# Raw five-engine kernel for four residual-layernorm graph layers: four graphs in flight, split float32r adjacency products, folded weights and loop-carried semaphore counts

A Trainium2 kernel in raw Bass, reviewed for correctness before it was run.

## The reference

~~~python
import numpy as np
import jax
import jax.numpy as jnp
def _softmax(x, axis=-1):
    return jax.nn.softmax(x, axis=axis)
def _gelu(x):
    return jax.nn.gelu(x, approximate=True)
def _silu(x):
    return jax.nn.silu(x)
def _sigmoid(x):
    return jax.nn.sigmoid(x)
def _layernorm(x, axis=-1, eps=1e-05):
    m = jnp.mean(x, axis=axis, keepdims=True)
    v = jnp.var(x, axis=axis, keepdims=True)
    return (x - m) / jnp.sqrt(v + eps)
def _scatter_add(tgt, idx, src, axis=0):
    return tgt.at[idx].add(src)
def _segment_sum(src, seg, n):
    return jax.ops.segment_sum(src, seg, n)
kernel_name = 'mk_adj_resnorm_d4_adj_r2_fe28ea'
def setup_inputs(seed: int=0):
    np.random.seed(seed)
    _w = jnp.asarray
    def _rec_inputs():
        import jax
        import jax.numpy as jnp
        _gk = jax.random.key(seed)
        x = -0.0005207 + 1.001 * jax.random.normal(jax.random.fold_in(_gk, 1), (16, 512, 64), jnp.float32)
        _w = (1.0 + jnp.arange(512, dtype=jnp.float32)) ** (-0.5)
        _w = _w / _w.mean()
        _pij = jnp.clip(0.03125 * _w[:, None] * _w[None, :], 0.0, 1.0)
        _a = jax.random.uniform(jax.random.fold_in(_gk, 2), (16, 512, 512)) < _pij
        _a = jnp.logical_or(_a, jnp.eye(512, dtype=bool))
        _af = _a.astype(jnp.float32)
        _af = _af * jax.random.uniform(jax.random.fold_in(_gk, 3), (16, 512, 512), jnp.float32, 0.05, 1)
        adj = _af
        return (x, adj)
    x, adj = _rec_inputs()
    def _L0_gnn_setup():
        import jax, jax.numpy as jnp
        import numpy as np
        key = jax.random.key(seed)
        k1, k2 = jax.random.split(key)
        B, N, D = (8, 2048, 64)
        x = jax.random.normal(k1, (B, N, D), dtype=jnp.float32)
        A = jax.random.uniform(k2, (B, N, N), dtype=jnp.float32)
        return {'x': x, 'A': A}
    _L0_gnn_all = _L0_gnn_setup()
    _L0_gnn_in = {k: v for k, v in _L0_gnn_all.items() if k in ()}
    del _L0_gnn_all
    def _L1_gnn_setup():
        import jax, jax.numpy as jnp
        import numpy as np
        B, N, F_IN, F_OUT = (32, 1024, 64, 64)
        key = jax.random.key(seed)
        k1, k2, k3 = jax.random.split(key, 3)
        vertices = jax.random.normal(k1, (B, N, F_IN), dtype=jnp.float32)
        g_mat = jax.random.uniform(k2, (B, N, N), dtype=jnp.float32)
        W = jax.random.normal(k3, (F_OUT, F_IN), dtype=jnp.float32) * (1.0 / np.sqrt(F_IN))
        return {'vertices': vertices, 'g_mat': g_mat, 'W': W}
    _L1_gnn_all = _L1_gnn_setup()
    _L1_gnn_in = {k: v for k, v in _L1_gnn_all.items() if k in ('W',)}
    del _L1_gnn_all
    def _L2_gnn_setup():
        import jax, jax.numpy as jnp
        import numpy as np
        K_ORDERS = 4
        def _cheb_forward(inputs, graph, weight, bias):
            B, N, C = inputs.shape
            eye = jnp.eye(N, dtype=graph.dtype)
            d = jnp.sum(graph, axis=-1) ** (-0.5)
            L = eye[None] - d[:, :, None] * graph * d[:, None, :]
            polys = [jnp.broadcast_to(eye, (B, N, N)), L]
            for _ in range(2, K_ORDERS):
                polys.append(2.0 * jnp.matmul(L, polys[-1]) - polys[-2])
            mul_L = jnp.stack(polys[:K_ORDERS], axis=0)
            prop = jnp.einsum('kbnm,bmc->kbnc', mul_L, inputs)
            out = jnp.einsum('kbnc,kcd->bnd', prop, weight[:, 0])
            return out + bias
        key = jax.random.key(seed)
        k1, k2, k3 = jax.random.split(key, 3)
        B, N, C, D = (8, 512, 64, 64)
        inputs = jax.random.normal(k1, (B, N, C), dtype=jnp.float32)
        graph = jax.random.uniform(k2, (B, N, N), dtype=jnp.float32)
        weight = jax.random.normal(k3, (K_ORDERS, 1, C, D), dtype=jnp.float32) * (2.0 / (C + D)) ** 0.5
        bias = jnp.zeros((1, 1, D), dtype=jnp.float32)
        return {'inputs': inputs, 'graph': graph, 'weight': weight, 'bias': bias}
    _L2_gnn_all = _L2_gnn_setup()
    _L2_gnn_in = {k: v for k, v in _L2_gnn_all.items() if k in ('weight', 'bias')}
    del _L2_gnn_all
    def _L3_gnn_setup():
        import jax, jax.numpy as jnp
        import numpy as np
        B, L, F = (8, 2048, 64)
        key = jax.random.key(seed)
        k1, k2, k3, k4 = jax.random.split(key, 4)
        text = jax.random.normal(k1, (B, L, F), dtype=jnp.float32)
        adj = jax.random.uniform(k2, (B, L, L), dtype=jnp.float32)
        weight = jax.random.normal(k3, (F, F), dtype=jnp.float32) * (1.0 / np.sqrt(F))
        bias = jax.random.normal(k4, (F,), dtype=jnp.float32) * 0.01
        return {'text': text, 'adj': adj, 'weight': weight, 'bias': bias}
    _L3_gnn_all = _L3_gnn_setup()
    _L3_gnn_in = {k: v for k, v in _L3_gnn_all.items() if k in ('weight', 'bias')}
    del _L3_gnn_all
    return {'x': x, 'adj': adj, 'L1_gnn_W': _L1_gnn_in['W'], 'L2_gnn_weight': _L2_gnn_in['weight'], 'L2_gnn_bias': _L2_gnn_in['bias'], 'L3_gnn_weight': _L3_gnn_in['weight'], 'L3_gnn_bias': _L3_gnn_in['bias']}
def reference(x, adj, L1_gnn_W, L2_gnn_weight, L2_gnn_bias, L3_gnn_weight, L3_gnn_bias):
    import jax
    import jax.numpy as jnp
    def _L0_gnn_ref(x, A):
        import jax, jax.numpy as jnp
        import numpy as np
        deg = jnp.clip(jnp.sum(A, axis=2, keepdims=True), 1.0, None)
        A_norm = A / deg
        messages = jnp.matmul(A_norm, x)
        return messages
    def _L1_gnn_ref(vertices, g_mat, W):
        import jax, jax.numpy as jnp
        import numpy as np
        B, N, F_IN, F_OUT = (32, 1024, 64, 64)
        agg = jnp.einsum('bnm,bmf->bnf', g_mat, vertices)
        out = jnp.einsum('bnf,of->bno', agg, W)
        return out
    def _L2_gnn_ref(inputs, graph, weight, bias):
        import jax, jax.numpy as jnp
        import numpy as np
        K_ORDERS = 4
        def _cheb_forward(inputs, graph, weight, bias):
            B, N, C = inputs.shape
            eye = jnp.eye(N, dtype=graph.dtype)
            d = jnp.sum(graph, axis=-1) ** (-0.5)
            L = eye[None] - d[:, :, None] * graph * d[:, None, :]
            polys = [jnp.broadcast_to(eye, (B, N, N)), L]
            for _ in range(2, K_ORDERS):
                polys.append(2.0 * jnp.matmul(L, polys[-1]) - polys[-2])
            mul_L = jnp.stack(polys[:K_ORDERS], axis=0)
            prop = jnp.einsum('kbnm,bmc->kbnc', mul_L, inputs)
            out = jnp.einsum('kbnc,kcd->bnd', prop, weight[:, 0])
            return out + bias
        return _cheb_forward(inputs, graph, weight, bias)
    def _L3_gnn_ref(text, adj, weight, bias):
        import jax, jax.numpy as jnp
        import numpy as np
        B, L, F = (8, 2048, 64)
        hidden = jnp.einsum('blf,fo->blo', text, weight)
        out = jnp.einsum('bij,bjo->bio', adj, hidden)
        return out + bias
    x = _layernorm(x + _L0_gnn_ref(x, adj), axis=-1)
    x = _layernorm(x + _L1_gnn_ref(x, adj, L1_gnn_W), axis=-1)
    x = _layernorm(x + _L2_gnn_ref(x, adj, L2_gnn_weight, L2_gnn_bias), axis=-1)
    x = _layernorm(x + _L3_gnn_ref(x, adj, L3_gnn_weight, L3_gnn_bias), axis=-1)
    return x
_drawn_inputs = setup_inputs
def setup_inputs(seed=0):
    import zlib
    import numpy as np
    out = dict(_drawn_inputs(seed))
    spreads = {'L2_gnn_bias': (0.0, 0.1)}
    factors = {'L3_gnn_bias': 8.0}
    for name, (base, spread) in spreads.items():
        noise = np.random.default_rng([zlib.crc32(name.encode()), seed]).standard_normal(out[name].shape)
        drawn = base * np.exp(spread * noise) if base else spread * noise
        out[name] = jnp.asarray(drawn.astype(out[name].dtype))
    for name, factor in factors.items():
        out[name] = (out[name] * factor).astype(out[name].dtype)
    return out
~~~

## The kernel

A first version; none has passed the check yet.

The kernel runs all four graph layers for sixteen graphs in four groups of four, keeping each transposed adjacency in SBUF as a float32r high part plus a float32r remainder. Each propagation is one stationary [hi|lo] feature block against both adjacency parts, and a small fp32 matmul then folds the two halves together and applies the layer weight. The Chebyshev layer is rewritten as three propagations that accumulate in one PSUM bank per graph, with the order-zero term added through a transposed x/d. Means are removed by centring x, the weights and the biases once, while the next group's adjacency is transposed and summed during the current group.

~~~python
import concourse.bass as bass
from concourse import mybir
from contextlib import ExitStack
F32 = mybir.dt.float32
F32R = mybir.dt.float32r
BF16 = mybir.dt.bfloat16
ALU = mybir.AluOpType
ACT = mybir.ActivationFunctionType
AX = mybir.AxisListType
SLOTS = 4
EPS = 1e-5
MEAN, LINEAR, CHEB0, XT, CHEB1, CHEB2, CONV = range(7)
STAGES = 7
NORMS = {MEAN: 0, LINEAR: 1, CHEB2: 2, CONV: 3}
OPERANDS = {MEAN: 0, LINEAR: 1, CHEB0: 2, CHEB1: 3, CHEB2: 4, CONV: 5}
FEEDS = {MEAN: LINEAR, LINEAR: CHEB0, CHEB0: CHEB1, CHEB1: CHEB2, CHEB2: CONV}
PARTS = {MEAN: 0, CHEB0: 1, CHEB1: 2, CHEB2: 3}
JOB_STAGES = (MEAN, LINEAR, CHEB0, CHEB1)
def resnorm_kernel(nc, x, adj, w1, w2, b2, w3, b3, out):
    graphs, nodes, feat = x.shape
    P = 128
    tiles = nodes // P
    jobs = SLOTS * tiles
    groups = graphs // SLOTS
    steps = STAGES * SLOTS
    wide = 2 * feat
    assert wide == P and graphs % SLOTS == 0
    a_view = adj.rearrange("b (t p) m -> b p t m", p=P)
    x_view = x.rearrange("b (t p) f -> b p t f", p=P)
    out_view = out.rearrange("b (t p) f -> b p t f", p=P)
    ctx = ExitStack()
    with ctx:
        def sb(name, shape, dt=F32):
            return ctx.enter_context(nc.sbuf_tensor(name, shape, dt))
        def sem(name):
            return ctx.enter_context(nc.semaphore(name))
        a_rows = [sb(f"a_rows{g}", [P, tiles, nodes]) for g in range(SLOTS)]
        at_hi = sb("at_hi", [P, 2, SLOTS, tiles, nodes], F32R)
        at_lo = sb("at_lo", [P, 2, SLOTS, tiles, nodes], F32R)
        centred = [sb(f"centred{g}", [P, tiles, feat]) for g in range(SLOTS)]
        xf = [sb(f"xf{g}", [P, tiles, feat]) for g in range(SLOTS)]
        xb = [sb(f"xb{g}", [P, tiles, feat]) for g in range(SLOTS)]
        x_over_d = [sb(f"x_over_d{g}", [P, tiles, feat]) for g in range(SLOTS)]
        dx = [sb(f"dx{g}", [P, tiles, feat]) for g in range(SLOTS)]
        operand = [sb(f"operand{g}", [P, tiles, wide], F32R) for g in range(SLOTS)]
        y = [sb(f"y{r}", [P, tiles, feat]) for r in range(2)]
        part = sb("part", [P, tiles, feat])
        square = sb("square", [P, tiles, feat])
        pt_sb = [sb(f"pt_sb{r}", [P, nodes]) for r in range(2)]
        summed = sb("summed", [P, nodes], BF16)
        cols = SLOTS * tiles
        rowsum = sb("rowsum", [P, cols])
        clipped = sb("clipped", [P, cols])
        inv_deg = sb("inv_deg", [P, cols])
        inv_sum = sb("inv_sum", [P, cols])
        d = sb("d", [P, cols])
        inv_d = sb("inv_d", [P, cols])
        feat_sum = sb("feat_sum", [P, cols])
        variance = sb("variance", [P, cols])
        var_eps = sb("var_eps", [P, cols])
        rstd = sb("rstd", [P, cols])
        minus_half = sb("minus_half", [P, cols])
        eps = sb("eps", [P, cols])
        ident = sb("ident", [P, P])
        fold_m = {s: sb(f"fold_m{s}", [P, wide]) for s in OPERANDS}
        fold_v0 = sb("fold_v0", [P, wide])
        w1_rows = sb("w1_rows", [feat, wide])
        w2_sb = sb("w2_sb", [P, 4, feat])
        b2_sb = sb("b2_sb", [P, 1, feat])
        b3_sb = sb("b3_sb", [P, 1, feat])
        w_sum = sb("w_sum", [P, 8])
        w_tmp = sb("w_tmp", [P, 2, feat])
        pt = [ctx.enter_context(nc.psum_tensor(f"pt{r}", [P, nodes], F32)) for r in range(2)]
        turned = [ctx.enter_context(nc.psum_tensor(f"turned{r}", [P, nodes], F32)) for r in range(2)]
        folded = [ctx.enter_context(nc.psum_tensor(f"folded{g}", [P, tiles, wide], F32))
                  for g in range(SLOTS)]
        a_loaded = [sem(f"a_loaded{g}") for g in range(SLOTS)]
        x_loaded = [sem(f"x_loaded{g}") for g in range(SLOTS)]
        stored = [sem(f"stored{g}") for g in range(SLOTS)]
        weights_loaded = sem("weights_loaded")
        turned_done = sem("turned_done")
        product_done = sem("product_done")
        fold_done = sem("fold_done")
        w1_turned = sem("w1_turned")
        at_hi_done = sem("at_hi_done")
        rows_summed = sem("rows_summed")
        pt_copied = sem("pt_copied")
        squared = sem("squared")
        hi_done = sem("hi_done")
        at_lo_done = sem("at_lo_done")
        feat_summed = sem("feat_summed")
        centred_done = sem("centred_done")
        part_done = sem("part_done")
        y_done = sem("y_done")
        cheb_done = sem("cheb_done")
        variance_done = sem("variance_done")
        norm_done = sem("norm_done")
        dx_done = sem("dx_done")
        lo_done = sem("lo_done")
        clip_done = sem("clip_done")
        stats_done = sem("stats_done")
        setup_done = sem("setup_done")
        ident_started = sem("ident_started")
        ident_done = sem("ident_done")
        var_done = sem("var_done")
        rstd_done = sem("rstd_done")
        biased_done = sem("biased_done")
        over_d_done = sem("over_d_done")
        d_done = sem("d_done")
        inv_d_done = sem("inv_d_done")
        def step_count(i, s, g):
            return i * steps + s * SLOTS + g + 1
        def norm_count(i, s, g):
            return i * (len(NORMS) * SLOTS) + NORMS[s] * SLOTS + g + 1
        def operand_count(i, s, g):
            return i * (len(OPERANDS) * SLOTS) + OPERANDS[s] * SLOTS + g + 1
        def part_count(i, s, g):
            return i * (len(PARTS) * SLOTS) + PARTS[s] * SLOTS + g + 1
        def cheb_count(i, s, g):
            return i * (2 * SLOTS) + (s == CHEB1) * SLOTS + g + 1
        def biased_count(i, s, g):
            return i * (2 * SLOTS) + (s == CHEB2) * SLOTS + g + 1
        def slot_count(i, g):
            return i * SLOTS + g + 1
        def job_count(i, job):
            return i * jobs + job + 1
        def cols_of(t, g):
            return t[:, g * tiles:(g + 1) * tiles]
        def by_row(t, g):
            return cols_of(t, g).unsqueeze(2).broadcast_to([P, tiles, feat])
        def stage_slot(n):
            return n // SLOTS, n % SLOTS
        def job_at(n):
            s, g = stage_slot(n)
            if s not in JOB_STAGES:
                return None
            return JOB_STAGES.index(s) * SLOTS + g
        EYE_V = {CHEB0: 0, CHEB1: 1, CHEB2: 2}
        SETUP_STEPS = 25
        block = ctx.enter_context(nc.Block())
        @block.sync
        def _(sp):
            def load_a(p, g):
                sp.dma_start(a_rows[g][:, :, :], a_view[p * SLOTS + g]).then_inc(a_loaded[g], 16)
            def load_x(p, g):
                sp.dma_start(centred[g][:, :, :], x_view[p * SLOTS + g]).then_inc(x_loaded[g], 16)
            def reload_a(p):
                for g in range(SLOTS):
                    sp.wait_ge(turned_done, job_count(p - 1, g * tiles + tiles - 1))
                    sp.wait_ge(rows_summed, job_count(p - 1, g * tiles + tiles - 1))
                    load_a(p, g)
            def reload_x(p):
                for g in range(SLOTS):
                    sp.wait_ge(y_done, norm_count(p - 1, MEAN, g))
                    load_x(p, g)
            def store(i):
                for g in range(SLOTS):
                    sp.wait_ge(norm_done, norm_count(i, CONV, g))
                    sp.dma_start(out_view[i * SLOTS + g], xf[g][:, :, :]).then_inc(stored[g], 16)
            for g in range(SLOTS):
                load_a(0, g)
                load_x(0, g)
            reload_a(1)
            with sp.Fori(0, groups - 2) as i:
                reload_x(i + 1)
                reload_a(i + 2)
                store(i)
            reload_x(groups - 1)
            store(groups - 2)
            store(groups - 1)
            for g in range(SLOTS):
                sp.wait_ge(stored[g], 16 * groups)
        @block.tensor
        def _(pe):
            def turn(p, job):
                g, c = job // tiles, job % tiles
                if c == 0:
                    pe.wait_ge(a_loaded[g], 16 * p + 16)
                if not (isinstance(p, int) and p == 0 and job < 2):
                    pe.wait_ge(at_lo_done, job_count(p, job) - 2)
                for t in range(tiles):
                    last = nc.tensor.transpose(turned[job % 2][:, t * P:(t + 1) * P],
                                               a_rows[g][:, t, c * P:(c + 1) * P], ident[:, :])
                last.then_inc(turned_done, 1)
            def product(i, s, g):
                r = g % 2
                if s != MEAN or g >= 2:
                    pe.wait_ge(pt_copied, step_count(i, s, g) - 2)
                if s == XT:
                    pe.wait_ge(over_d_done, slot_count(i, g))
                    for u in range(tiles // 2):
                        last = nc.tensor.transpose(pt[r][:, u * P:(u + 1) * P],
                                                   x_over_d[g][:, 2 * u:2 * u + 2, :], ident[:, :])
                    last.then_inc(product_done, 1)
                    return
                if s == MEAN:
                    pe.wait_ge(at_lo_done, job_count(i, g * tiles + tiles - 1))
                pe.wait_ge(lo_done, operand_count(i, s, g))
                for c in range(tiles):
                    for a in (at_hi, at_lo):
                        last = nc.tensor.matmul(pt[r][:, :], operand[g][:, c, :], a[:, i % 2, g, c, :],
                                                start=(c == 0 and a is at_hi),
                                                stop=(c == tiles - 1 and a is at_lo))
                last.then_inc(product_done, 1)
            def fold(i, s, g):
                r = g % 2
                pe.wait_ge(pt_copied, step_count(i, s, g))
                if s == MEAN:
                    pe.wait_ge(y_done, i * (len(NORMS) * SLOTS))
                if s == XT:
                    pe.wait_ge(part_done, part_count(i, CHEB0, g))
                    for u in range(tiles // 2):
                        last = nc.tensor.matmul(folded[g][:, 2 * u:2 * u + 2, feat:wide],
                                                pt_sb[r][:, u * P:(u + 1) * P], fold_v0[:, :],
                                                start=False, stop=False, skip_group_check=True)
                    last.then_inc(fold_done, 1)
                    return
                for t in range(tiles):
                    last = nc.tensor.matmul(folded[g][:, t, :], pt_sb[r][:, t * P:(t + 1) * P],
                                            fold_m[s][:, :],
                                            start=(t == 0 and s not in (CHEB1, CHEB2)),
                                            stop=(t == tiles - 1), skip_group_check=True)
                last.then_inc(fold_done, 1)
            pe.wait_ge(ident_done, 1)
            pe.wait_ge(weights_loaded, 16 * 8)
            nc.tensor.transpose(pt[0][:, 0:feat], w1_rows[:, :], ident[0:feat, 0:feat]).then_inc(w1_turned, 1)
            for job in range(jobs):
                turn(0, job)
            pe.wait_ge(setup_done, SETUP_STEPS)
            def group(i, last_group):
                for n in range(steps):
                    s, g = stage_slot(n)
                    product(i, s, g)
                    if job_at(n) is not None and not last_group:
                        turn(i + 1, job_at(n))
                    if n > 0:
                        fold(i, *stage_slot(n - 1))
                fold(i, *stage_slot(steps - 1))
            with pe.Fori(0, groups - 1) as i:
                group(i, False)
            group(groups - 1, True)
        @block.scalar
        def _(act):
            act.dma_start(w1_rows[:, 0:feat], w1).then_inc(weights_loaded, 16)
            act.dma_start(w1_rows[:, feat:wide], w1).then_inc(weights_loaded, 16)
            for half in (0, feat):
                act.dma_start(w2_sb[half:half + feat, :, :],
                              w2.rearrange("k o c d -> c (k o) d")).then_inc(weights_loaded, 16)
                act.dma_start(fold_m[CONV][half:half + feat, 0:feat], w3).then_inc(weights_loaded, 16)
            act.dma_start(b2_sb[:, 0, :], b2[0, 0, :].partition_broadcast(P)).then_inc(weights_loaded, 16)
            act.dma_start(b3_sb[:, 0, :], b3.partition_broadcast(P)).then_inc(weights_loaded, 16)
            def turned_hi(p, job):
                g, c = job // tiles, job % tiles
                act.wait_ge(turned_done, job_count(p, job))
                nc.scalar.activation(at_hi[:, p % 2, g, c, :], turned[job % 2][:, :],
                                     ACT.Copy).then_inc(at_hi_done, 1)
            def sum_rows(p, job):
                g, t = job // tiles, job % tiles
                if t == 0:
                    act.wait_ge(a_loaded[g], 16 * p + 16)
                if g == 0 and t == 0:
                    act.wait_ge(stats_done, p)
                    act.wait_ge(inv_d_done, p)
                if not (isinstance(p, int) and p == 0 and job == 0):
                    act.wait_ge(rows_summed, job_count(p, job) - 1)
                nc.scalar.activation(summed[:, :], a_rows[g][:, t, :], ACT.Copy,
                                     accum_out=rowsum[:, job:job + 1]).then_inc(rows_summed, 1)
            def copy_pt(i, s, g):
                r = g % 2
                act.wait_ge(product_done, step_count(i, s, g))
                if s != MEAN or g >= 2:
                    act.wait_ge(fold_done, step_count(i, s, g) - 2)
                n = nodes if s != XT else tiles // 2 * P
                nc.scalar.activation(pt_sb[r][:, 0:n], pt[r][:, 0:n], ACT.Copy).then_inc(pt_copied, 1)
            def square_y(i, s, g):
                act.wait_ge(y_done, norm_count(i, s, g))
                if not (isinstance(i, int) and i == 0 and s == MEAN and g == 0):
                    act.wait_ge(variance_done, norm_count(i, s, g) - 1)
                nc.scalar.activation(square[:, :, :], y[g % 2][:, :, :], ACT.Square,
                                     scale=feat ** -0.5).then_inc(squared, 1)
            def hi_first(p, g):
                act.wait_ge(centred_done, slot_count(p, g))
                act.wait_ge(product_done, p * steps - SLOTS + g + 1 if not isinstance(p, int) or p else 0)
                nc.scalar.activation(operand[g][:, :, 0:feat], centred[g][:, :, :],
                                     ACT.Copy).then_inc(hi_done, 1)
            def hi(i, s, g):
                if s == LINEAR:
                    act.wait_ge(dx_done, slot_count(i, g))
                    src = dx[g]
                elif s in (CHEB0, CHEB1):
                    act.wait_ge(cheb_done, cheb_count(i, s, g))
                    src = xf[g]
                else:
                    act.wait_ge(norm_done, norm_count(i, s, g))
                    src = xf[g]
                act.wait_ge(product_done, step_count(i, s, g))
                nc.scalar.activation(operand[g][:, :, 0:feat], src[:, :, :], ACT.Copy).then_inc(hi_done, 1)
            for g in range(SLOTS):
                hi_first(0, g)
            for job in range(jobs):
                turned_hi(0, job)
                sum_rows(0, job)
            def group(i, last_group):
                def incoming(n):
                    copy_pt(i, *stage_slot(n))
                    if job_at(n) is not None and not last_group:
                        turned_hi(i + 1, job_at(n))
                incoming(0)
                incoming(1)
                for n in range(steps):
                    s, g = stage_slot(n)
                    if n > 0:
                        before = stage_slot(n - 1)
                        if before[0] in FEEDS:
                            hi(i, *before)
                    if s in NORMS:
                        square_y(i, s, g)
                    if s == CONV and not last_group:
                        hi_first(i + 1, g)
                    if job_at(n) is not None and not last_group:
                        sum_rows(i + 1, job_at(n))
                    if n + 2 < steps:
                        incoming(n + 2)
            with act.Fori(0, groups - 1) as i:
                group(i, False)
            group(groups - 1, True)
        @block.vector
        def _(dve):
            count = [0]
            def setup(ins):
                count[0] += 1
                ins.then_inc(setup_done, 1)
                dve.wait_ge(setup_done, count[0])
            def sum_feat(p, g):
                dve.wait_ge(x_loaded[g], 16 * p + 16)
                nc.vector.tensor_reduce(cols_of(feat_sum, g), centred[g][:, :, :], AX.X, ALU.add)\
                    .then_inc(feat_summed, 1)
            def centre(p, g):
                dve.wait_ge(feat_summed, slot_count(p, g))
                nc.vector.scalar_tensor_tensor(centred[g][:, :, :], by_row(feat_sum, g), -1.0 / feat,
                                               centred[g][:, :, :], ALU.mult, ALU.add)\
                    .then_inc(centred_done, 1)
            def lo_first(p, g):
                dve.wait_ge(hi_done, operand_count(p, MEAN, g))
                nc.vector.tensor_tensor(operand[g][:, :, feat:wide], centred[g][:, :, :],
                                        operand[g][:, :, 0:feat].bitcast(F32), ALU.subtract)\
                    .then_inc(lo_done, 1)
            def turned_lo(p, job):
                g, c = job // tiles, job % tiles
                dve.wait_ge(at_hi_done, job_count(p, job))
                nc.vector.tensor_tensor(at_lo[:, p % 2, g, c, :], turned[job % 2][:, :],
                                        at_hi[:, p % 2, g, c, :].bitcast(F32), ALU.subtract)\
                    .then_inc(at_lo_done, 1)
            def clip(p):
                dve.wait_ge(rows_summed, job_count(p, jobs - 1))
                nc.vector.tensor_scalar(clipped[:, :], rowsum[:, :], 1.0, None, ALU.max).then_inc(clip_done, 1)
            def invert(p):
                dve.wait_ge(clip_done, p + 1)
                nc.vector.reciprocal(inv_deg[:, :], clipped[:, :])
                nc.vector.reciprocal(inv_sum[:, :], rowsum[:, :]).then_inc(stats_done, 1)
            def read_fold(i, s, g):
                own = folded[g][:, :, 0:feat]
                if (s, g) == (CHEB2, 0):
                    dve.wait_ge(cheb_done, cheb_count(i, CHEB1, SLOTS - 1))
                elif s == CHEB1 or s == CHEB0 and g > 0:
                    dve.wait_ge(cheb_done, cheb_count(i, s, g) - 1)
                elif s in (MEAN, CHEB2) and g > 0:
                    dve.wait_ge(y_done, norm_count(i, s, g) - 1)
                dve.wait_ge(fold_done, step_count(i, s, g))
                if s == MEAN:
                    dve.wait_ge(stats_done, i + 1)
                    nc.vector.tensor_tensor(part[:, :, :], own, by_row(inv_deg, g), ALU.mult)\
                        .then_inc(part_done, 1)
                    residual = centred[g]
                elif s in (CHEB0, CHEB1):
                    factor = -1.0 if s == CHEB0 else -2.0
                    nc.vector.scalar_tensor_tensor(part[:, :, :], own, factor, by_row(inv_sum, g),
                                                   ALU.mult, ALU.mult).then_inc(part_done, 1)
                    dve.wait_ge(part_done, part_count(i, s, g))
                    if s == CHEB0:
                        dve.wait_ge(biased_done, biased_count(i, LINEAR, g))
                        dve.wait_ge(over_d_done, slot_count(i, g))
                    nc.vector.tensor_tensor(xf[g][:, :, :], part[:, :, :], dx[g][:, :, :], ALU.add)\
                        .then_inc(cheb_done, 1)
                    return
                elif s == CHEB2:
                    nc.vector.scalar_tensor_tensor(part[:, :, :], folded[g][:, :, feat:wide], -1.0,
                                                   by_row(d, g), ALU.mult, ALU.mult).then_inc(part_done, 1)
                    residual = xb[g]
                elif s == LINEAR:
                    residual = xf[g]
                else:
                    dve.wait_ge(biased_done, biased_count(i, CHEB2, g))
                    residual = xb[g]
                if s in (MEAN, CHEB2):
                    dve.wait_ge(part_done, part_count(i, s, g))
                    own = part[:, :, :]
                nc.vector.tensor_tensor(y[g % 2][:, :, :], own, residual[:, :, :], ALU.add)\
                    .then_inc(y_done, 1)
            def sum_squares(i, s, g):
                dve.wait_ge(squared, norm_count(i, s, g))
                nc.vector.tensor_reduce(cols_of(variance, g), square[:, :, :], AX.X, ALU.add)\
                    .then_inc(variance_done, 1)
            def normalise(i, s, g):
                dve.wait_ge(rstd_done, norm_count(i, s, g))
                if s == MEAN:
                    dve.wait_ge(stored[g], 16 * i)
                nc.vector.tensor_tensor(xf[g][:, :, :], y[g % 2][:, :, :], by_row(rstd, g), ALU.mult)\
                    .then_inc(norm_done, 1)
                if s == LINEAR:
                    dve.wait_ge(norm_done, norm_count(i, s, g))
                    dve.wait_ge(d_done, i + 1)
                    nc.vector.tensor_tensor(dx[g][:, :, :], xf[g][:, :, :], by_row(d, g), ALU.mult)\
                        .then_inc(dx_done, 1)
            def lo(i, s, g):
                dve.wait_ge(hi_done, operand_count(i, FEEDS[s], g))
                src = dx[g] if s == LINEAR else xf[g]
                nc.vector.tensor_tensor(operand[g][:, :, feat:wide], src[:, :, :],
                                        operand[g][:, :, 0:feat].bitcast(F32), ALU.subtract)\
                    .then_inc(lo_done, 1)
            setup(nc.vector.memset(minus_half[:, :], -0.5))
            setup(nc.vector.memset(eps[:, :], EPS))
            for s in (MEAN, LINEAR, CONV):
                setup(nc.vector.memset(fold_m[s][:, feat:wide], 0.0))
            setup(nc.vector.memset(fold_v0[:, :], 0.0))
            for g in range(SLOTS):
                sum_feat(0, g)
                centre(0, g)
            for g in range(SLOTS):
                lo_first(0, g)
            dve.wait_ge(ident_done, 1)
            for s in (MEAN, CHEB0, CHEB1, CHEB2):
                setup(nc.vector.tensor_tensor(fold_m[s][:, 0:feat], ident[:, 0:feat], ident[:, feat:wide],
                                              ALU.add))
            dve.wait_ge(weights_loaded, 16 * 8)
            dve.wait_ge(w1_turned, 1)
            w1_t = fold_m[LINEAR][:, 0:feat]
            w3_c = fold_m[CONV][:, 0:feat]
            setup(nc.vector.tensor_copy(w1_t, pt[0][:, 0:feat]))
            nc.vector.tensor_reduce(w_sum[:, 0:4], w2_sb[:, :, :], AX.X, ALU.add)
            nc.vector.tensor_reduce(w_sum[:, 4:5], w1_t, AX.X, ALU.add)
            nc.vector.tensor_reduce(w_sum[:, 5:6], w3_c, AX.X, ALU.add)
            nc.vector.tensor_reduce(w_sum[:, 6:7], b2_sb[:, 0, :], AX.X, ALU.add)
            setup(nc.vector.tensor_reduce(w_sum[:, 7:8], b3_sb[:, 0, :], AX.X, ALU.add))
            setup(nc.vector.scalar_tensor_tensor(w2_sb[:, :, :], w_sum[:, 0:4].unsqueeze(2).broadcast_to([P, 4, feat]),
                                                 -1.0 / feat, w2_sb[:, :, :], ALU.mult, ALU.add))
            for n, w in enumerate((w1_t, w3_c, b2_sb[:, 0, :], b3_sb[:, 0, :])):
                setup(nc.vector.scalar_tensor_tensor(w, w_sum[:, 4 + n:5 + n].broadcast_to([P, feat]),
                                                     -1.0 / feat, w, ALU.mult, ALU.add))
            w_k = [w2_sb[:, k, :] for k in range(4)]
            v1, v2, v3 = (fold_m[s][:, feat:wide] for s in (CHEB0, CHEB1, CHEB2))
            setup(nc.vector.tensor_scalar(v3, w_k[3], 2.0, None, ALU.mult))
            setup(nc.vector.scalar_tensor_tensor(v2, w_k[3], 2.0, w_k[2], ALU.mult, ALU.add))
            setup(nc.vector.tensor_scalar(v2, v2, 2.0, None, ALU.mult))
            setup(nc.vector.scalar_tensor_tensor(w_tmp[:, 0, :], w_k[3], 3.0, w_k[1], ALU.mult, ALU.add))
            setup(nc.vector.scalar_tensor_tensor(v1, w_k[2], 2.0, w_tmp[:, 0, :], ALU.mult, ALU.add))
            setup(nc.vector.tensor_tensor(w_tmp[:, 0, :], w_k[0], w_k[1], ALU.add))
            setup(nc.vector.tensor_tensor(w_tmp[:, 1, :], w_k[2], w_k[3], ALU.add))
            for h in range(2):
                rows = slice(h * feat, (h + 1) * feat)
                ins = nc.vector.scalar_tensor_tensor(fold_v0[rows, rows], w_tmp[rows, 0, :], -1.0,
                                                     w_tmp[rows, 1, :], ALU.mult, ALU.subtract)
            setup(ins)
            assert count[0] == SETUP_STEPS, count[0]
            for job in range(jobs):
                turned_lo(0, job)
            clip(0)
            invert(0)
            def group(i, last_group):
                def split_job(n):
                    if n < steps and job_at(n) is not None and not last_group:
                        turned_lo(i + 1, job_at(n))
                split_job(0)
                for n in range(steps):
                    s, g = stage_slot(n)
                    before = stage_slot(n - 1) if n > 0 else (None, None)
                    if before[0] in NORMS:
                        normalise(i, *before)
                    if s != XT:
                        read_fold(i, s, g)
                    if before[0] in FEEDS:
                        lo(i, *before)
                    if s == CONV and not last_group and g > 0:
                        lo_first(i + 1, g - 1)
                    split_job(n + 1)
                    if s in NORMS:
                        sum_squares(i, s, g)
                    if s == CHEB2 and not last_group:
                        sum_feat(i + 1, g)
                        centre(i + 1, g)
                    if (s, g) == (CONV, 0) and not last_group:
                        clip(i + 1)
                        invert(i + 1)
                normalise(i, CONV, SLOTS - 1)
                if not last_group:
                    lo_first(i + 1, SLOTS - 1)
            with dve.Fori(0, groups - 1) as i:
                group(i, False)
            group(groups - 1, True)
        @block.gpsimd
        def _(pool):
            nc.gpsimd.memset(ident[:, :], 0.0).then_inc(ident_started, 1)
            pool.wait_ge(ident_started, 1)
            nc.gpsimd.affine_select(out=ident[:, :], in_=ident[:, :], compare_op=ALU.not_equal, fill=1.0,
                                    base=0, pattern=[[-1, P]], channel_multiplier=1).then_inc(ident_done, 1)
            def root(p):
                pool.wait_ge(rows_summed, job_count(p, jobs - 1))
                if not isinstance(p, int) or p:
                    pool.wait_ge(part_done, p * (len(PARTS) * SLOTS))
                nc.gpsimd.tensor_tensor(d[:, :], rowsum[:, :], minus_half[:, :], ALU.pow).then_inc(d_done, 1)
                pool.wait_ge(d_done, p + 1)
                nc.gpsimd.tensor_tensor(inv_d[:, :], rowsum[:, :], d[:, :], ALU.mult).then_inc(inv_d_done, 1)
            def root_var(i, s, g):
                pool.wait_ge(variance_done, norm_count(i, s, g))
                nc.gpsimd.tensor_tensor(cols_of(var_eps, g), cols_of(variance, g), cols_of(eps, g),
                                        ALU.add).then_inc(var_done, 1)
                pool.wait_ge(var_done, norm_count(i, s, g))
                nc.gpsimd.tensor_tensor(cols_of(rstd, g), cols_of(var_eps, g), cols_of(minus_half, g),
                                        ALU.pow).then_inc(rstd_done, 1)
            def add_bias(i, s, g):
                bias = b2_sb if s == LINEAR else b3_sb
                pool.wait_ge(norm_done, norm_count(i, s, g))
                nc.gpsimd.tensor_tensor(xb[g][:, :, :], xf[g][:, :, :], bias[:, :, :].broadcast_to([P, tiles, feat]),
                                        ALU.add).then_inc(biased_done, 1)
            def over_d(i, g):
                pool.wait_ge(norm_done, norm_count(i, LINEAR, g))
                pool.wait_ge(inv_d_done, i + 1)
                nc.gpsimd.tensor_tensor(x_over_d[g][:, :, :], xf[g][:, :, :], by_row(inv_d, g), ALU.mult)\
                    .then_inc(over_d_done, 1)
            pool.wait_ge(setup_done, SETUP_STEPS)
            root(0)
            def group(i, last_group):
                for n in range(steps):
                    s, g = stage_slot(n)
                    before = stage_slot(n - 1) if n > 0 else (None, None)
                    if before[0] == LINEAR:
                        over_d(i, before[1])
                        add_bias(i, *before)
                    if before[0] == CHEB2:
                        add_bias(i, *before)
                    if s in NORMS:
                        root_var(i, s, g)
                    if (s, g) == (CONV, 0) and not last_group:
                        root(i + 1)
            with pool.Fori(0, groups - 1) as i:
                group(i, False)
            group(groups - 1, True)
_INS = ['x', 'adj', 'L1_gnn_W', 'L2_gnn_weight', 'L2_gnn_bias', 'L3_gnn_weight', 'L3_gnn_bias']
_OUTS = [((16, 512, 64), 'float32')]
def kernel(**inputs):
    import numpy as _np
    import concourse.bacc as _bacc
    from concourse import mybir as _mybir
    from concourse.bass_utils import run_bass_kernel_spmd as _run
    nc = _bacc.Bacc("TRN2", target_bir_lowering=False, num_devices=1)
    arrays, args = {}, []
    for name in _INS:
        a = _np.ascontiguousarray(inputs[name])
        arrays[f"in_{name}_dram"] = a
        args.append(nc.dram_tensor(f"in_{name}_dram", a.shape, _mybir.dt.from_np(a.dtype), kind="ExternalInput").ap())
    for i, (shape, dtype) in enumerate(_OUTS):
        dt = _mybir.dt.from_np(_np.dtype(dtype))
        args.append(nc.dram_tensor(f"out_{i}_dram", shape, dt, kind="ExternalOutput").ap())
    resnorm_kernel(nc, *args)
    r = _run(nc, [arrays], core_ids=[0])
    got = tuple(r.results[0][f"out_{i}_dram"] for i in range(len(_OUTS)))
    return got[0]
~~~

## The check

The check is the build for the chip, then a run in the instruction-level simulator with its race detector on. The run must end, and the outputs must be finite and agree with the reference within bounds. The ways it can end:

A. it passes
B. a data race: two accesses to the same memory (SBUF, PSUM or DRAM) that nothing orders, a PSUM bank conflict among them
C. a semaphore race: a wait that different increments can meet, or an increment or clear that is not ordered with a wait and can change what the wait sees
D. deadlock or hang: instructions wait on each other for ever, whether the build finds the cycle, the simulator stops, or the run times out
E. NaN or inf turns up in an output or on the way
F. wrong values: finite, but they differ from the reference by more than the check allows
G. a read of memory that was never written or still holds another tile's data, or an access out of bounds
H. the build refuses the kernel: no space, an operand or instruction that the hardware rules do not allow, or a check of the builder such as low-precision accumulation
I. the chip stops the program with an error

## The review, before the run

**Space.** SBUF comes to 209184 bytes per partition: 163840 for `a_rows`, `at_hi` and `at_lo`, 20480 for the five feature arrays, 8192 for `operand`, and the rest small. The Trainium skill's SBUF page leaves about 208 KiB (212992), so it fits with some 3.8 KB over. PSUM is 2 `pt` + 2 `turned` + 4 `folded` = 8 banks of 2 KiB, exactly full.

**Algebra.** With M = dAd, T1 = T0 − M·T0, T2 = T0 − 2M(T0+T1) and T3 = T0 − M(3T0+4T1+2T2).
- This gives v1 = W1+2W2+3W3, v2 = 2W2+4W3, v3 = 2W3 and V0 = ΣW, which is what setup builds. `fold_v0` holds −V0, and the final factor −d restores its sign.
- CHEB1 needs A·d(T0+T1). It gets it because the own columns accumulate with `start` false.
- Every centring is legal: each residual, weight output and bias has zero feature mean.

**PSUM written-bits.** Only t == 0 of MEAN, LINEAR, CHEB0 and CONV starts a bank. That clears the bits of the whole bank, so t = 1..3 overwrite. XT, CHEB1 and CHEB2 then add to columns already written.

**PSUM banks.**
- `turned`: `turn` waits for `at_lo_done` of job−2. DVE reads only after `at_hi_done`, so ACT and DVE never read the bank together.
- `pt`: the wait is `pt_copied` ≥ step−2. MEAN slots 0 and 1 skip it, but the closing `fold` of the previous group has already waited for the last copy.
- `folded`: XT waits `part_done` of CHEB0 before writing the other half of a bank DVE was reading. MEAN waits `y_done` ≥ 16i. The other stages are ordered through the chain y or cheb → hi → lo → product.

**SBUF reuse.**
- `at_hi[p % 2]` of group i+1 replaces group i−1. PE issues `turn(i+1, ·)` after all of that group's products.
- `a_rows` is reloaded after both `turned_done` and `rows_summed`; `centred` after MEAN's `y_done`.
- `xf` in CHEB0 waits `biased_done` and `over_d_done`. MEAN's `normalise` waits `stored[g]` ≥ 16i.
- `operand` is rewritten after `product_done`, and `lo` follows `hi_done`.
- `rowsum` is guarded by `stats_done` and `inv_d_done`; `d` by `part_done` ≥ 16p.
- `y[g % 2]`: `rstd_done` of step n−1 implies a DVE instruction issued after `normalise` of n−2, so same-engine reuse is also ordered.

**Counts.**
- Setup makes 6+4+1+1+1+4+8 = 25 increments.
- There are eight weight DMAs against 128.
- `hi_done` and `lo_done` run 24 per group. At CONV slot 0, `hi(CHEB2, 3)` comes before `hi_first(i+1, 0)`, so the order matches `operand_count`.
- Each semaphore has one incrementing engine. Successive DMAs on one per-slot semaphore are separated by consumers.
- SP loads a and x for groups 0..3 and stores all four.

**Deadlock.**
- In the tightest case `product(n)` needs `lo(n−4)`, which DVE runs in iteration n−3 after `read_fold(n−3)`. PE issues that fold in iteration n−2.
- ACT's `incoming(n)` follows `hi(n−4)`.
- DVE's `split_job(n+1)` needs PE step n+1, which needs only DVE iteration n−2.
- The prologue is acyclic: `w1_turned` comes before any `turn` that waits on DVE.

**Numerics and initialisation.** All four hi/lo cross products are kept. Row sums are positive because of the diagonal, so pow and reciprocal are finite. `accum_out` goes to fp32 `rowsum`, although the discarded `summed` is bf16; the ScalarE tables page says the accumulator adds fp32 results. XT copies only the 256 columns it wrote.

**Least trust.** The builder's acceptance of a few forms is the weakest point. They are a three-dimensional `transpose` input and a `[P, 2, feat]` matmul output in XT, `i % 2` in register addressing, `ALU.pow` on GpSimd, and the bf16 output beside `accum_out`. Nothing shown contradicts any of them. Second is same-engine ordering where only the last of several instructions increments (`invert`, `w_sum`, `fold_v0`), which relies on in-order completion.

Chances: A 0.68, B 0.08, C 0.02, D 0.03, E 0.01, F 0.05, G 0.02, H 0.10, I 0.01.

Forecast: A.

## The result

The version passed the check.

## Why

The run shows a build, a finished simulation with no race reported, and outputs within bounds. The explanations below are traced from the code. No run with a part left out is shown, so every slip named here is marked not run.

**Accumulation in `folded`.** Each graph owns one bank, and CHEB0, XT, CHEB1 and CHEB2 all build up sums in it. The flag is `start=(t == 0 and s not in (CHEB1, CHEB2))`. The Trainium skill's PSUM page says a starting matmul clears the written-bits of the whole bank in the quadrants it writes.
- The start at t = 0 therefore leaves t = 1..3 to overwrite and set their own bits. XT, CHEB1 and CHEB2 then add.
- With `start` on every t of CHEB0, t = 3 would clear the bits of t = 0..2. XT would then overwrite columns `feat:wide` of those tiles and lose the v1 term, and CHEB1 would overwrite their own columns and lose the CHEB0 product: finite, wrong values (not run).

**A PE write beside a DVE read of one bank.** XT writes columns `feat:wide` of the bank whose columns `0:feat` DVE reads for CHEB0. `pe.wait_ge(part_done, part_count(i, CHEB0, g))` orders the two directly. The `pt_copied` wait before it already implies that order: ACT issues XT's `copy_pt` after `hi` of CHEB0 for the same slot, and that `hi` waits for `cheb_done`. With no such order, disjoint columns would not help, because conflicts go by bank and quadrant (not run).

**`turned`, two banks.** PE writes, ACT reads, then DVE reads. DVE waits for `at_hi_done` of its job, and PE waits for `at_lo_done` at `job_count(p, job) - 2`. Job 16 of the sequence thus needs 15 finished remainders, and the last of those is job 14, the previous user of bank 0. A wait one lower would let PE write a bank DVE may still be reading (not run).

**`pt` and `pt_sb` at the loop edge.** MEAN slots 0 and 1 skip both ring waits.
- The closing `fold(i, *stage_slot(steps - 1))` waits for the last `pt_copied`, so PE may rewrite `pt`.
- The next product follows that fold in PE order, so its `product_done` also tells ACT that `pt_sb` is free.

**`xf`.** CHEB0 overwrites it only after `biased_done` and `over_d_done`, since GpSimd reads it for both. MEAN's `normalise` waits for `stored[g]` at 16·i, so the output DMA has left. CONV waits for the CHEB2 bias before it rewrites `xf`.

**Same-engine reads of fresh results.** These carry semaphores: `part_done` before `part` is read, `clip_done` before `invert`, and a wait inside every `setup`. `lo` waits for `hi_done`, which itself follows the write of its source.

**Counts.** Setup gives 6 + 4 + 1 + 1 + 1 + 4 + 8 = 25. Per group there are 28 products, 28 folds, 24 high and 24 low operand halves, 16 parts, 16 norms and 8 cheb results, which match the helper functions. On the four compute engines, four groups are three loop trips plus the peeled last one; SP's loop makes two trips. Stage and slot numbers are Python constants inside a trip, so what reaches the registers are expressions in `i`: a multiple plus a constant, or `i % 2`.

**Numbers.** With M = dAd, T3 = T0 − M(3T0 + 4T1 + 2T2). Setup's v1 = W1 + 2W2 + 3W3, v2 = 2W2 + 4W3 and v3 = 2W3 follow. `fold_v0` holds −ΣW, so the final factor −d restores +T0·ΣW. Rows stay at zero feature mean because x, weights and biases are centred. `square` scaled by `feat ** -0.5` therefore sums to the variance.

**Not settled.** The error margin is not shown. Nor does a run show which waits are redundant, or how a different number of groups would behave.

## On a chip

The pass leaves open how close float32r rounding, the `accum_out` row sums and GpSimd's `ALU.pow` on a chip come to the simulator's values; nothing shown settles that. It also leaves open real timing where only the last of several VectorE instructions increments, as in `invert`. The code relies there on in-order completion, while the Trainium skill's VectorE page reports stale same-engine reads between two consecutive instructions with no semaphore between them.

## The review in hindsight

The forecast was right. The step that decided it was working out each shared PSUM bank with its wait: the two-deep rings on `turned` and `pt`, the `part_done` wait before XT, and the written-bits left by a start at t = 0 only. The same pass through the algebra showed that CHEB1's own columns are meant to accumulate, so the missing start there is not an error.

The largest remaining doubt, 0.10 on the build, fell on forms such as the three-dimensional transpose input and `i % 2` in an address. The build accepted them, and nothing in the code could have settled that beforehand.

One real gap is that `pt_sb` was not walked. Its MEAN slots 0 and 1 skip the `fold_done` wait, and what protects them is the PE order of the closing fold before the next product. The review closed `pt` at that edge but not its SBUF copy.

## What to carry to other kernels

Where several matmul groups build up one PSUM bank, write down which instruction carries the start flag and which columns still have their written-bits set after it. The flag clears the whole bank in the written quadrants, not only the output's columns.

Guard a bank between engines even when they touch different columns of it.

Where a ring wait is skipped on a loop's first slots, find the instruction at the end of the previous trip that stands in for it, once for each buffer in the ring.
